# A change to a kernel

A Trainium2 kernel in raw Bass. Each change is traced through the code before it is run; then its result is given, and at the end why.

## The inputs

From the reference program:

~~~python
kernel_name = 'mk_vit_tower_cls_d1_tok_img1024_r4_911b40'
~~~

The reference program's inputs, by name, type and shape:

~~~text
x: float32 [32, 3, 256, 256]
cls_tok: float32 [1, 1, 256]
L0_tok_scharr: float32 [2, 1, 3, 3]
L0_attn_W1: float32 [256, 1024]
L0_attn_b1: float32 [1024]
L0_attn_W2: float32 [256, 256]
L0_attn_b2: float32 [256]
L0_attn_gamma: float32 [256]
L0_attn_beta: float32 [256]
L0_ffn_r1_w: float32 [128, 262]
L0_ffn_r1_b: float32 [128]
L0_ffn_r2_w: float32 [32, 128]
L0_ffn_w_up: float32 [32, 1024, 256]
L0_ffn_w_down: float32 [32, 256, 512]
L0_ffn_a_up: float32 [16, 256, 256]
L0_ffn_a_down: float32 [16, 256, 128]
~~~

## The kernel

This version passes the check below. Parts that the changes do not touch are left out, as marked.

~~~python
from contextlib import ExitStack
import numpy as np
import concourse.bass as bass
from concourse import mybir
P = 128
C3 = 3
D = 256
R = 256
S = R + 1
H = 16
DH = D // H
NE = 32
HID = 128
NST = 8
INTER = 512
AINTER = 128
# ... lines 17 to 20 left out
GRAY = (0.2989, 0.587, 0.114)
# ... lines 22 to 31 left out
CMV = CMK + 256
CBE = CMV + 512
CLE = CBE + 128
CIE = CLE + 128
# ... lines 36 to 43 left out
CBH = CP1 + 2
CRS = CBH + 128
CQM = CRS + 1
CE2 = CQM + 8
NC_ = CE2 + 2
def constants(nb):
# ... lines 50 to 67 left out
    c[:, CBE:CBE + 128] = e[:, None] == e[None, :]
    c[:, CLE:CLE + 128] = (e[:, None] == e[None, :]) & (ch[:, None] < ch[None, :])
# ... lines 70 to 84 left out
    c[:, CBH:CBH + 128] = -0.5 * c[:, CBE:CBE + 128]
# ... lines 86 to 88 left out
def build(nc, x, cls_rows, w1, b1uv, b1qk, w2, b2, gb, taps, r1w, r1s, r1b, r2w, wexp, consts, out,
          NB=32, CAP=321):
    f32, f32r, bf16, i32 = mybir.dt.float32, mybir.dt.float32r, mybir.dt.bfloat16, mybir.dt.int32
# ... lines 92 to 94 left out
    JN = NB // 4
    CH = JN * S
    ctx = ExitStack()
    with ctx:
# ... lines 99 to 101 left out
        def sem(name):
            assert name not in names
            names.add(name)
# ... lines 105 to 110 left out
        cst = sb("cst", [P, NC_])
        ident = cst[:, CI:CI + 128]
# ... lines 113 to 116 left out
        slot_token = sb("slot_token", [P, 3 * NE], i32)
# ... lines 118 to 146 left out
        ps_all = ctx.enter_context(nc.psum_tensor("ps_s", [P, 2, 2, 2, D], f32))
        ps_s = [ps_all[:, i] for i in range(2)]
# ... lines 149 to 180 left out
        with nc.Block() as block:
            loads = [
                (cst[:, :], consts), (w1f, w1.rearrange("(k p) n -> p k n", p=P)), (w2f, w2.rearrange("(k p) n -> p k n", p=P)),
# ... lines 184 to 211 left out
            def _(dve):
                tally = [0]
                def link(ins):
                    tally[0] += 1
                    ins.then_inc(su_dve, 1)
                    dve.wait_ge(su_dve, tally[0])
# ... lines 218 to 221 left out
                link(nc.vector.tensor_scalar(ve["z"][:, 0:1], mv["z"][:, 0, 1:2], LN_EPS, None, ALU.add))
# ... lines 223 to 225 left out
                for kt in range(2):
                    nc.vector.tensor_scalar(betaf[:, kt, :], ident, 0.0, gbf[:, 2 + kt:3 + kt], ALU.mult, ALU.add)
# ... lines 228 to 233 left out
                for dy in range(3):
                    for f in range(2):
                        shift = cst[0:3 * HB, CSH + 32 * dy:CSH + 32 * dy + 32]
# ... lines 237 to 239 left out
                        else:
                            last = nc.vector.scalar_tensor_tensor(band[:, f, :], shift, tap, band[:, f, :], ALU.mult, ALU.add)
# ... lines 242 to 246 left out
                nc.vector.tensor_tensor(uvp[:, 0, :], ps_f[1][:, :], b1uv_sb[:, :], ALU.add)
                link(nc.vector.tensor_tensor(bias2[:, :], ps_av[0][:, 0:256], b2f, ALU.add))
                dve.wait_ge(su_act, 1)
                for a in range(2):
                    nc.vector.tensor_scalar(kc[:, a, :], cst[:, CMK + 128 * a:CMK + 128 * a + 128], qkcf[:, 2 + a, 0:1], None, ALU.mult)
                    nc.vector.tensor_scalar(qc[:, a, :], cst[:, CQM:CQM + 8], qkcf[:, a, 0:1], None, ALU.mult)
                    nc.vector.tensor_scalar(bk4[:, 2 * a:2 * a + 2], b1qk_sb[:, 2:4], cst[:, CE2 + a:CE2 + a + 1], None, ALU.mult)
                dve.wait_ge(su_pool, 2)
                link(nc.vector.tensor_tensor(
                    vcf[0:96, :].rearrange("p (e c x) -> p e c x", e=2, c=8)[:, :, :, 0:DH],
                    cst[0:96, CMV:CMV + 512].rearrange("p (e c x) -> p e c x", e=2, c=8)[:, :, :, 0:DH],
# ... lines 258 to 262 left out
                nc.vector.tensor_scalar(r1st[:, :], r1st[:, :], cst[0:96, CRS:CRS + 1], None, ALU.mult)
                dve.wait_ge(su_act, 2)
                link(nc.vector.tensor_tensor(ccv[0:32, :].rearrange("p (h d) -> p h d", d=DH),
                                             uvc[0:32, 256:512].rearrange("p (h d) -> p h d", d=DH),
                                             sccf[0:32, :].unsqueeze(2).to_broadcast([32, H, DH]), ALU.mult))
            @block.tensor
            def _(pe):
# ... lines 270 to 274 left out
                for m in range(4):
                    for kt in range(2):
                        last = nc.tensor.matmul(ps_s[0][:, 0, 0, 32 * m:32 * m + 32], w1f[:, kt, 512 + 128 * m:640 + 128 * m],
# ... lines 278 to 289 left out
            def _(act):
                act.wait_ge(su_pe, 2)
                act.wait_ge(loaded, 16 * len(loads))
                for m in range(4):
                    nc.scalar.activation(qkcf[:, m, :], ps_s[0][:, 0, 0, 32 * m:32 * m + 32], ACT.Silu, bias=b1qk_sb[:, m:m + 1])
# ... lines 295 to 369 left out
        def _(pe):
# ... lines 371 to 387 left out
            def proj_qk(n, m, kind, unit):
# ... lines 389 to 391 left out
                for a in range(2):
                    col = 512 + 256 * kind + 128 * a
                    for kt in range(2):
                        last = mm3(bank(unit)[:, 256 * a:256 * a + 256],
                                   (w1s[:, 0, kt, col:col + 128], w1s[:, 1, kt, col:col + 128]),
# ... lines 397 to 416 left out
            def score(n, r, m, t):
# ... lines 418 to 421 left out
                for kt in range(2):
                    for j in range(4):
                        last = nc.tensor.matmul(ps_s[j // 2][:, j % 2, kt, :], k2[r % 2][32 * j:32 * j + 32, e, a, kt * 128:kt * 128 + 128],
# ... lines 425 to 519 left out
        def _(act):
            def body(n, r):
                a, b, c, d, e, gm = n + 2, n + 1, n, n - 1, n - 2, n + 3
                def silu_scores(t):
                    act.wait_ge(scores, 4 * c + t + 1)
                    wait(act, av_ps, 4 * (c - 1) + t + 1)
                    for i in range(2):
                        nc.scalar.activation(at[:, t, 2 * i:2 * i + 2, :, 0:R].rearrange("p j k q -> p (j k) q"),
                                             ps_s[i][:, :, :, :].rearrange("p j k q -> p (j k) q"), ACT.Silu).then_inc(attn, 1)
# ... lines 529 to 532 left out
                def silu_q():
                    act.wait_ge(qk_ps, 2 * b + 1)
                    for t in range(2):
                        last = nc.scalar.activation(q2[(r + 1) % 2][:, t, :], bank("B1")[:, 256 * t:256 * t + 256], ACT.Silu,
                                                    bias=b1qk_sb[:, t:t + 1])
                    last.then_inc(qk_act, 1)
                def silu_k():
                    act.wait_ge(qk_ps, 2 * b + 2)
                    for t in range(2):
                        for par in range(2):
                            last = nc.scalar.activation(k2[(r + 1) % 2][:, par, t, :], bank("B2")[:, 256 * t:256 * t + 256], ACT.Silu,
                                                        bias=bk4[:, 2 * par + t:2 * par + t + 1], scale=cst[:, CE2 + par:CE2 + par + 1])
# ... lines 545 to 574 left out
                if has(gm):
                    act.wait_ge(x_loaded, 32 * (gm + 1))
                    wait(act, gray_out, 16 * gm)
                    nc.scalar.activation(g[:, :, :], xb[:, :, 0, :], ACT.Copy,
                                         scale=float(np.float32(GRAY[0]) / 2)).then_inc(gray_a, 1)
# ... lines 580 to 614 left out
        def _(dve):
            def norm_stats(src, k, done_bn, done_stat, done_ve, eps, m):
# ... lines 617 to 623 left out
                if done_ve is not None:
                    nc.vector.tensor_scalar(ve[k][:, :], mv[k][:, :, 1], eps, None, ALU.add).then_inc(done_ve, 1)
# ... lines 626 to 633 left out
            def body(n, r):
                a, b, c, d, e, gm = n + 2, n + 1, n, n - 1, n - 2, n + 3
                def edges(hf):
# ... lines 637 to 639 left out
                    nc.vector.tensor_tensor(h0[:, hf, :], edge[:, hf, 0, :], edge[:, hf, 1, :], ALU.add).then_inc(h0_done, 1)
# ... lines 641 to 647 left out
                def biased(hf):
                    dve.wait_ge(uv_ps, 2 * b + hf + 1)
                    wait(dve, uv_act, 2 * b + hf - 1)
                    nc.vector.tensor_tensor(uvp[:, hf, :], bank(("B3", "B4")[hf])[:, :], b1uv_sb[:, :], ALU.add).then_inc(uv_sum, 1)
# ... lines 652 to 668 left out
                if has(gm):
                    dve.wait_ge(gray_a, gm + 1)
                    nc.vector.scalar_tensor_tensor(g[:, :, :], xb[:, :, 1, :], float(np.float32(GRAY[1]) / 2), g[:, :, :],
                                                   ALU.mult, ALU.add).then_inc(gray_sum, 1)
# ... lines 673 to 676 left out
                if has(gm):
                    dve.wait_ge(gray_sum, 2 * gm + 1)
                    nc.vector.scalar_tensor_tensor(g[:, :, :], xb[:, :, 2, :], float(np.float32(GRAY[2]) / 2), g[:, :, :],
                                                   ALU.mult, ALU.add).then_inc(gray_sum, 1)
                if has(d):
# ... lines 682 to 685 left out
                    nc.vector.tensor_tensor(h2[:, :, :], bank("D3")[:, :].rearrange("p (a q) -> p a q", a=2), h0b[(r - 1) % 4][:, :, :],
                                            ALU.add).then_inc(h2_done, 1)
# ... lines 688 to 704 left out
                if has(d):
# ... lines 706 to 710 left out
                    nc.vector.tensor_scalar(sq[:, :, 0:1], mv["x"][:, :, 1:2], float(D) / (D - 1), None, ALU.mult).then_inc(mean_sq, 1)
                    nc.vector.tensor_reduce(stats8[:, :, 2:3], xf[:, :, :], AX.X, ALU.min)
                    dve.wait_ge(mean_sq, d + 1)
                    nc.vector.tensor_tensor(sq[:, :, 1:2], sq[:, :, 1:2], mv["x"][:, :, 1:2], ALU.add).then_inc(var_sq, 1)
                if has(b):
                    biased(1)
                if has(d):
# ... lines 718 to 720 left out
                    for hf in range(2):
                        nc.vector.tensor_scalar(axf[:, hf, :], axf[:, hf, :], 1e-6, None, ALU.is_lt, ALU.add,
                                                accum_out=stats8[:, hf, 5:6])
                    dve.wait_ge(sq_root, d + 1)
                    nc.vector.tensor_copy(stats8[:, :, 1:2], sq[:, :, 0:1])
                    nc.vector.tensor_scalar(stats8[:, :, 4:5], sq[:, :, 1:2], float(D) ** 0.5, None, ALU.mult).then_inc(st_done, 1)
# ... lines 727 to 732 left out
        def _(pool):
# ... lines 734 to 736 left out
            def body(n, r):
# ... lines 738 to 747 left out
                if has(a):
                    pool.wait_ge(h0_done, 2 * a + 2)
                    wait(pool, h2_done, a - 3)
                    nc.gpsimd.tensor_tensor(h0b[(r + 2) % 4][:, :, :], h0[:, :, :],
                                            bias2[:, :].unsqueeze(1).to_broadcast([P, 2, D]), ALU.add).then_inc(h0b_done, 1)
# ... lines 753 to 797 left out
            def link(ins, value=None):
                tally[0] += 1
                assert value is None or value == tally[0], (value, tally[0])
                ins.then_inc(s, 1)
                eng.wait_ge(s, tally[0])
# ... lines 803 to 810 left out
        def tiles(k, n):
            return ps_s[k][:, :, :, :].rearrange("p a k q -> p (a k q)")[:, 0:n * NE].rearrange("p (t e) -> p t e", e=NE)
# ... lines 813 to 831 left out
        def _(dve):
# ... lines 833 to 837 left out
            nc.vector.tensor_tensor(clsr, h0[:, 1, :], bias2[:, :], ALU.add)
            dve.wait_ge(ct_pe, 1)
            link(nc.vector.tensor_tensor(y[B, 0, :].rearrange("p (c e d) -> p e c d", e=2, d=DH),
                                         ps_av[0][B, :].rearrange("p (e c x) -> p e c x", e=2, c=8)[:, :, :, 0:DH],
                                         ccv[B, :].rearrange("p (c e d) -> p e c d", e=2, d=DH), ALU.add))
# ... lines 843 to 845 left out
            link(nc.vector.tensor_scalar(ve["z"][B, 0:1], mv["z"][B, 0, 1:2], LN_EPS * S * S, None, ALU.add), 5)
# ... lines 847 to 853 left out
            link(nc.vector.tensor_tensor(h2[B, 0, :], ps_f[1][B, 0:256], clsr[B, :], ALU.add))
# ... lines 855 to 863 left out
            nc.vector.tensor_scalar(sq[B, 0, 0:1], mv["x"][B, 0, 1:2], float(D) / (D - 1), None, ALU.mult)
            link(nc.vector.tensor_tensor(sq[B, 0, 1:2], mv["x"][B, 0, 0:1], mv["x"][B, 0, 0:1], ALU.mult))
            link(nc.vector.tensor_tensor(sq[B, 0, 1:2], sq[B, 0, 1:2], mv["x"][B, 0, 1:2], ALU.add), SQ_)
            dve.wait_ge(ct_act, 1)
            link(nc.vector.tensor_scalar(axf[B, 0, :], axf[B, 0, :], 1e-6, None, ALU.is_lt, ALU.add, accum_out=stats8[B, 0, 5:6]))
            dve.wait_ge(ct_pool, 3)
            link(nc.vector.tensor_copy(stats8[B, 0, 1:2], sq[B, 0, 0:1]))
            link(nc.vector.tensor_scalar(stats8[B, 0, 4:5], sq[B, 0, 1:2], float(D) ** 0.5, None, ALU.mult), ST_)
            dve.wait_ge(ct_pe, 4)
            link(nc.vector.tensor_copy(xft[:, 0, :, 0:128], zps))
            dve.wait_ge(ct_pe, 5)
            nc.vector.tensor_tensor(xft[:, 1, :, 0:128], zps, xft[:, 0, :, 0:128].bitcast(f32), ALU.subtract)
            link(nc.vector.tensor_copy(stt[0:NST, 0:128], ps_av[0][0:NST, 0:128]), XT_)
            dve.wait_ge(ct_pe, 6)
            link(nc.vector.tensor_copy(pre_cls[:, :], ps_f[1][:, 256:384]), PRE_)
        @block.gpsimd
        def _(pool):
            pool.wait_ge(ct_dve, 5)
            nc.gpsimd.tensor_tensor(rs["z"][B, 0:1], ve["z"][B, 0:1], n05[B, 0:1], ALU.pow).then_inc(ct_pool, 1)
            pool.wait_ge(ct_dve, VH_)
            nc.gpsimd.tensor_scalar(ve["h"][B, 0:1], mv["h"][B, 0, 1:2], LN_EPS, None, ALU.add).then_inc(cls_var, 1)
            pool.wait_ge(cls_var, 1)
            nc.gpsimd.tensor_tensor(rs["h"][B, 0:1], ve["h"][B, 0:1], n05[B, 0:1], ALU.pow).then_inc(ct_pool, 1)
            pool.wait_ge(ct_dve, SQ_)
            nc.gpsimd.tensor_tensor(sq[B, 0, :], sq[B, 0, :], n05[B, 2:4], ALU.pow).then_inc(ct_pool, 1)
        @block.scalar
        def _(act):
            def gelu(c):
                act.wait_ge(hid_load[c], 16)
                nc.scalar.activation(hid[c][:, 0:TI * P], hid[c][:, 0:TI * P], ACT.Gelu, bias=r1b_c[:, 0:1]).then_inc(hid_act, 1)
            gelu(0)
            gelu(1)
            act.wait_ge(ct_dve, XF_)
            nc.scalar.activation(axf[B, 0, :], xf[B, 0, :], ACT.Abs).then_inc(ct_act, 1)
            gelu(2)
            gelu(3)
            act.wait_ge(ct_dve, PRE_)
            nc.scalar.activation(pre_cls[:, :], pre_cls[:, :], ACT.Gelu, bias=r1b_c[:, 0:1]).then_inc(hid_act, 1)
        @block.tensor
        def _(pe):
            def logits(c):
                pe.wait_ge(hid_act, c + 1)
                for i in range(TI):
                    q = 4 * i + c
                    nc.tensor.matmul(tiles(q // 32, 32)[:, q % 32, :], hid[c][:, i * P:(i + 1) * P], r2w_sb[:, :], start=True, stop=True)
            for t in range(4):
                last = nc.tensor.transpose(ps_av[0][B, 128 * t:128 * t + 128], clsav[:, t, :], ident)
            last.then_inc(ct_pe, 1)
            pe.wait_ge(ct_dve, Z_)
            for kt in range(2):
                last = nc.tensor.transpose(ps_f[0][:, 128 * kt:128 * kt + 128], z[:, 0, kt * 128:kt * 128 + 128], ident)
            last.then_inc(ct_pe, 1)
            logits(0)
            pe.wait_ge(ct_dve, ZT_)
            for kt in range(2):
                last = mm3(ps_f[1][:, 0:256], (zt[:, 0, kt, 0:128], zt[:, 1, kt, 0:128]), (w2s[:, 0, kt, :], w2s[:, 1, kt, :]), kt == 0, kt == 1)
            last.then_inc(ct_pe, 1)
            logits(1)
            pe.wait_ge(ct_dve, XF_)
            for kt in range(2):
                last = nc.tensor.transpose(ps_f[0][:, 128 * kt:128 * kt + 128], xf[:, 0, kt * 128:kt * 128 + 128], ident)
            last.then_inc(ct_pe, 1)
            pe.wait_ge(ct_dve, ST_)
            nc.tensor.transpose(ps_av[0][0:NST, 0:128], stats8[:, 0, :], ident).then_inc(ct_pe, 1)
            logits(2)
            pe.wait_ge(ct_dve, XT_)
            for kt in range(2):
                mm3(ps_f[1][:, 256:384], (r1ws[:, 0, kt, :], r1ws[:, 1, kt, :]), (xft[:, 0, kt, 0:128], xft[:, 1, kt, 0:128]), kt == 0, False)
            nc.tensor.matmul(ps_f[1][:, 256:384], r1st[:, :], stt[:, 0:128], start=False, stop=True).then_inc(ct_pe, 1)
            logits(3)
            pe.wait_ge(hid_act, 5)
            nc.tensor.matmul(ps_av[1][:, 0:NE], pre_cls[:, :], r2w_sb[:, :], start=True, stop=True)
        classes.close()
        ph1.close()
        WAU = 2 * 2 * INTER
        WDN = WAU + 2 * 2 * AINTER
        WCOL = WDN + 5 * D
        WMID = WDN // 2
        raw_stack = ExitStack()
        raw = [raw_stack.enter_context(nc.sbuf_tensor(f"raw{i}", [P, WCOL], f32)) for i in range(2)]
        up_load = [sem("up_load0"), sem("up_load1")]
        down_load = [sem("down_load0"), sem("down_load1")]
        router = ExitStack()
# ... lines 947 to 952 stand in the diff
        TINY = 2.0 ** -126
        ROUND = 1.5 * 2.0 ** 23
        H3 = 3 * NE
        pool_ = s2("shared", [P, 27712])
        def region(at_, shape, dt=f32):
            n = int(np.prod(shape[1:])) // (2 if dt == bf16 else 1)
            t = pool_[:, at_:at_ + n]
            t = t.bitcast(dt) if dt != f32 else t
            if len(shape) == 3:
                t = t.rearrange("p (a b) -> p a b", a=shape[1])
            return t
        Q32, Q16 = NQ * NE, NQ * NE // 2
        dlog, expd, rest, score_t = (region(Q32 * k, [P, NQ, NE]) for k in range(4))
        first, second, routed, sign_fs, hit, hit2 = (region(4 * Q32 + Q16 * k, [P, NQ, NE], bf16) for k in range(6))
# ... lines 967 to 973 stand in the diff
        at_hi = [region(2 * LO + HI * k, [P, NQ, H3], bf16) for k in range(2)]
        hi_pt = [region(2 * LO + 2 * HI + HP * k, [P, NQ, 2 * H3], bf16) for k in range(2)]
        assert ex0 + 4 * CH + SCA <= 27712 and 2 * LO + 2 * HI + 2 * HP <= 27712
        iota_b = s2("iota_b", [P, NE], bf16)
        iota_h = s2("iota_h", [P, H3], bf16)
        iota_l = s2("iota_l", [P, P], bf16)
        code2 = s2("code2", [P, NQ, 2], bf16)
        e_two = s2("e_two", [P, NQ, 2], bf16)
        hi_two = s2("hi_two", [P, 2, NQ, 2], bf16)
        lo_two = s2("lo_two", [P, 2, NQ, 2], bf16)
        top = s2("top", [P, NQ])
        gap = s2("gap", [P, NQ])
        gap_e = s2("gap_e", [P, NQ])
        den = s2("den", [P, NQ])
        pair = s2("pair", [P, NQ])
        who = s2("who", [P, 2, NQ])
        mine = s2("mine", [P, 2, NQ])
        ia = s2("ia", [P, 2, NQ], i32)
        ib = s2("ib", [P, 2, NQ], i32)
        slot1 = s2("slot1", [P, 2, NQ])
        slot_i = s2("slot_i", [P, 2, NQ], i32)
        vacant = s2("vacant", [P, H3])
# ... lines 996 to 1009 stand in the diff
        offset = s2("offset", [P, 1])
        groups = [(k, min(32, NT - 32 * k)) for k in range((NT + 31) // 32)]
        banks = [ps_av[0], ps_av[1], ps_f[0], ps_f[1]]
        iota_m = cst[:, CIE:CIE + NE].unsqueeze(1).to_broadcast([P, NQ, NE])
        se = score_e.rearrange("p (j s) -> p j s", s=S)
        def wide(t, n=NQ):
            return t.unsqueeze(2).to_broadcast([P, n, NE])
        def twos(t, w):
            return t.unsqueeze(2).to_broadcast([P, NQ, w // 2, 2])
        def row2(t, w):
            return t[:, :].rearrange("p (h z) -> p h z", z=2).unsqueeze(1).to_broadcast([P, NQ, w // 2, 2])
        def by2(t):
            return t.rearrange("p q (h z) -> p q h z", z=2)
        block_stack = ExitStack()
        block = block_stack.enter_context(nc.Block())
        rt_dve, d_ready, gap_ready, exp_done, gap_done, meta_ready, score_ready, clsk_ready = (sem(n) for n in (
            "rt_dve", "d_ready", "gap_ready", "exp_done", "gap_done", "meta_ready", "score_ready", "clsk_ready"))
        se_ps, secls_ps, se_act, se_ready, cand_set, counted, signs, totals, cut_set = (sem(n) for n in (
            "se_ps", "secls_ps", "se_act", "se_ready", "cand_set", "counted", "signs", "totals", "cut_set"))
        sign_done, x_act, x_dve, sum_ps, off_step, off_set, v_ready, kept_ready, vt_ps, vcls_ps = (sem(n) for n in (
            "sign_done", "x_act", "x_dve", "sum_ps", "off_step", "off_set", "v_ready", "kept_ready", "vt_ps", "vcls_ps"))
        hot_hi, hip_done, hot_done, inv_ps, meta_out = (sem(n) for n in ("hot_hi", "hip_done", "hot_done", "inv_ps", "meta_out"))
        @block.sync
        def _(sp):
            for m in range(2):
                sp.dma_start(raw[m][:, 0:WDN], wexp[m, :, 0:WDN]).then_inc(up_load[m], 16)
            sp.dma_start(raw[0][:, WDN:WCOL], wexp[0, :, WDN:WCOL]).then_inc(down_load[0], 16)
            sp.wait_ge(meta_ready, 1)
            for c in range(4):
                for hf in range(2):
                    sp.dma_start(by_image[c * JN:(c + 1) * JN, 1 + 128 * hf:129 + 128 * hf, D:ROW].rearrange("b p w -> p b w"),
                                 meta[:, 4 * hf + c:NT:8, :]).then_inc(meta_out, 16)
            sp.dma_start(by_image[:, 0, D:ROW], meta[B, NT, :]).then_inc(meta_out, 16)
            sp.wait_ge(meta_out, 144)
        @block.scalar
        def _(act):
            act.wait_ge(d_ready, 1)
            nc.scalar.activation(expd, dlog, ACT.Exp).then_inc(exp_done, 1)
            act.wait_ge(gap_ready, 1)
            nc.scalar.activation(gap_e[:, :], gap[:, :], ACT.Exp).then_inc(gap_done, 1)
            act.wait_ge(se_ps, 1)
            for b in range(2, 4):
# ... lines 1052 to 1072 stand in the diff
                    o, i = (t[:, 0:NT, 0:H3].rearrange("p (j f c) h -> p f j c h", f=2, c=4)[:, hf] for t in (hi_pt[k], at_hi[k]))
                    nc.scalar.activation(o, i, ACT.Copy, scale=cst[:, CP1 + hf:CP1 + hf + 1])
                nc.scalar.activation(hi_pt[k][:, NT, 0:H3], at_hi[k][:, NT, :], ACT.Copy, scale=0.0).then_inc(hip_done, 1)
        @block.tensor
        def _(pe):
            pe.wait_ge(score_ready, 1)
            for i in range(TI):
                last = nc.tensor.transpose(banks[i // 4][:, 128 * (i % 4):128 * (i % 4) + 128],
                                           score_t[:, 4 * i:4 * i + 4, :].rearrange("p c e -> p (c e)"), ident)
# ... lines 1082 to 1101 stand in the diff
                for i in range(half * TI // 2, (half + 1) * TI // 2):
                    at_ = S * (i // 2) + 1 + 128 * (i % 2)
                    last = nc.tensor.transpose(tiles(half, 32)[:, (4 * i) % 32:(4 * i) % 32 + 4, :].rearrange("p c e -> p (c e)"),
                                               weighed[:, at_:at_ + 128], ident)
                last.then_inc(vt_ps, 1)
            pe.wait_ge(kept_ready, 1)
            nc.tensor.matmul(ps_av[0][0:NB, 0:NE], clsk[:, 0:NB], cst[:, CBE:CBE + NE], start=True, stop=True).then_inc(vcls_ps, 1)
            cuts = (0, 33, NQ)
            for k in range(2):
                pe.wait_ge(hip_done, k + 1)
                for half in range(2):
                    pe.wait_ge(hot_done, 2 * k + half + 1)
                    for q in range(cuts[half], cuts[half + 1]):
                        last = nc.tensor.matmul(ps_f[0][:, 0:2 * H3], at_lo[k][:, q, :], hi_pt[k][:, q, :],
                                                start=k == 0 and q == 0, stop=k == 1 and q == NQ - 1)
            last.then_inc(inv_ps, 1)
        @block.vector
        def _(dve):
            tally = {}
            def link(ins, s=rt_dve):
                tally[s] = tally.get(s, 0) + 1
# ... lines 1123 to 1130 stand in the diff
            nc.vector.memset(mine[:, :, NT:NQ], 0.0)
            nc.vector.tensor_copy(iota_b[:, :], cst[:, CIE:CIE + NE])
            nc.vector.tensor_scalar(iota_h[:, :], cst[:, CIO:CIO + H3], -192.0, None, ALU.add)
            nc.vector.tensor_copy(iota_l[:, :], cst[:, CIO:CIO + P])
            link(nc.vector.tensor_copy(code2[:, :, :], cst[:, CTN:CTN + NQ].unsqueeze(2).to_broadcast([P, NQ, 2])))
            for k, n in groups:
                nc.vector.tensor_reduce(top[:, 32 * k:32 * k + n], tiles(k, n), AX.X, ALU.max)
            link(nc.vector.tensor_reduce(top[:, NT:NQ], ps_av[1][:, 0:NE], AX.X, ALU.max))
            for k, n in groups:
                nc.vector.tensor_tensor(dlog[:, 32 * k:32 * k + n, :], tiles(k, n), wide(top[:, 32 * k:32 * k + n], n), ALU.subtract)
            link(nc.vector.tensor_tensor(dlog[:, NT, :], ps_av[1][:, 0:NE], top[:, NT:NQ].to_broadcast([P, NE]), ALU.subtract), d_ready)
            link(nc.vector.scalar_tensor_tensor(hit, dlog, 0.0, iota_m, ALU.is_equal, ALU.mult))
            link(nc.vector.tensor_reduce(who[:, 0, :], hit, AX.X, ALU.min))
            link(nc.vector.tensor_copy(e_two[:, :, :], who[:, 0, :].unsqueeze(2).to_broadcast([P, NQ, 2])))
            link(nc.vector.tensor_tensor(by2(first), row2(iota_b, NE), twos(e_two[:, :, :], NE), ALU.is_equal))
            link(nc.vector.scalar_tensor_tensor(rest, first, -1e30, dlog, ALU.mult, ALU.add))
            link(nc.vector.tensor_reduce(gap[:, :], rest, AX.X, ALU.max), gap_ready)
            link(nc.vector.tensor_tensor(hit, rest, wide(gap[:, :]), ALU.is_equal))
            link(nc.vector.tensor_tensor(hit2, hit, iota_b[:, :].unsqueeze(1).to_broadcast([P, NQ, NE]), ALU.mult))
            link(nc.vector.tensor_reduce(who[:, 1, :], hit2, AX.X, ALU.min))
            link(nc.vector.tensor_copy(e_two[:, :, :], who[:, 1, :].unsqueeze(2).to_broadcast([P, NQ, 2])))
            link(nc.vector.tensor_tensor(by2(second), row2(iota_b, NE), twos(e_two[:, :, :], NE), ALU.is_equal))
            nc.vector.tensor_tensor(routed, first, second, ALU.add)
            dve.wait_ge(exp_done, 1)
            link(nc.vector.tensor_reduce(den[:, :], expd, AX.X, ALU.add))
            link(nc.vector.reciprocal(den[:, :], den[:, :]))
            link(nc.vector.tensor_tensor(expd, expd, wide(den[:, :]), ALU.mult))
            link(nc.vector.tensor_tensor(score_t, expd, routed, ALU.mult), score_ready)
            link(nc.vector.tensor_tensor(clsk[0:32, :].rearrange("p (c e) -> p c e", c=4),
                                         score_t[0:32, NT, :].unsqueeze(1).to_broadcast([32, 4, NE]),
                                         cst[0:32, CTK:CTK + 4].unsqueeze(2).to_broadcast([32, 4, NE]), ALU.mult), clsk_ready)
            dve.wait_ge(gap_done, 1)
            link(nc.vector.tensor_scalar(pair[:, :], gap_e[:, :], 1.0, None, ALU.add))
            link(nc.vector.reciprocal(pair[:, :], pair[:, :]))
            nc.vector.tensor_copy(meta[:, :, 0], pair[:, :])
            nc.vector.tensor_tensor(meta[:, :, 1], gap_e[:, :], pair[:, :], ALU.mult)
            link(nc.vector.tensor_scalar(meta[:, :, 2], who[:, 0, :], 64.0, None, ALU.add), meta_ready)
            nc.vector.tensor_tensor(sign_fs, first, second, ALU.subtract)
            dve.wait_ge(se_ps, 1)
            for b in range(2):
                last = nc.vector.tensor_copy(se[:, 2 * b:2 * b + 2, 1:S], banks[b][:, :].rearrange("p (j s) -> p j s", j=2))
            dve.wait_ge(secls_ps, 1)
# ... lines 1173 to 1197 stand in the diff
            for half in range(2):
                h0_, h1_ = half * CH // 2, (half + 1) * CH // 2
                link(nc.vector.scalar_tensor_tensor(weighed[:, h0_:h1_], rank[:, h0_:h1_], offset[:, 0:1], cand_x[:, h0_:h1_],
                                                    ALU.add, ALU.mult), v_ready)
            link(nc.vector.tensor_tensor(clsk[:, 0:NB].rearrange("p (c j) -> p c j", c=4),
                                         weighed.rearrange("p (j s) -> p j s", s=S)[:, :, 0].unsqueeze(1).to_broadcast([P, 4, JN]),
                                         cst[:, CTM:CTM + NB].rearrange("p (c j) -> p c j", c=4), ALU.mult), kept_ready)
            for g_, n in groups:
                dve.wait_ge(vt_ps, g_ + 1)
                q = slice(32 * g_, 32 * g_ + n)
                link(nc.vector.tensor_tensor(picked[:, q, :], tiles(g_, n), sign_fs[:, q, :], ALU.mult))
                nc.vector.tensor_reduce(mine[:, 0, q], picked[:, q, :], AX.X, ALU.max)
                nc.vector.tensor_reduce(mine[:, 1, q], picked[:, q, :], AX.X, ALU.min)
            dve.wait_ge(vcls_ps, 1)
            link(nc.vector.tensor_tensor(picked[0:NB, NT, :], ps_av[0][0:NB, 0:NE], sign_fs[0:NB, NT, :], ALU.mult))
            nc.vector.tensor_reduce(mine[0:NB, 0, NT:NQ], picked[0:NB, NT, :], AX.X, ALU.max)
            link(nc.vector.tensor_reduce(mine[0:NB, 1, NT:NQ], picked[0:NB, NT, :], AX.X, ALU.min))
            nc.vector.tensor_scalar(ia[:, 0, :], mine[:, 0, :], 1.0 / LEV, None, ALU.mult)
            nc.vector.tensor_scalar(ia[:, 1, :], mine[:, 1, :], -1.0 / LEV, None, ALU.mult)
            nc.vector.tensor_scalar(ib[:, 0, :], mine[:, 0, :], 2.0 ** 24, None, ALU.min)
            link(nc.vector.tensor_scalar(ib[:, 1, :], mine[:, 1, :], -2.0 ** 24, -1.0, ALU.max, ALU.mult))
            nc.vector.tensor_scalar(ia[:, :, :], ia[:, :, :], 15, None, ALU.arith_shift_right)
            link(nc.vector.tensor_scalar(ib[:, :, :], ib[:, :, :], LEV - 1, None, ALU.bitwise_and))
            link(nc.vector.tensor_tensor(slot1[:, :, :], ia[:, :, :], ib[:, :, :], ALU.add))
            link(nc.vector.scalar_tensor_tensor(slot_i[:, :, :], slot1[:, :, :], float(CAP), slot1[:, :, :], ALU.is_le, ALU.mult))
            nc.vector.tensor_scalar(ia[:, :, :], slot_i[:, :, :], 7, None, ALU.arith_shift_right)
            link(nc.vector.tensor_scalar(ib[:, :, :], slot_i[:, :, :], P - 1, None, ALU.bitwise_and))
            for k in range(2):
                nc.vector.scalar_tensor_tensor(hi_two[:, k, :, :], who[:, k, :].unsqueeze(2).to_broadcast([P, NQ, 2]), 3.0,
                                               ia[:, k, :].unsqueeze(2).to_broadcast([P, NQ, 2]), ALU.mult, ALU.add)
                last = nc.vector.tensor_copy(lo_two[:, k, :, :], ib[:, k, :].unsqueeze(2).to_broadcast([P, NQ, 2]))
            link(last)
            for k in range(2):
                link(nc.vector.tensor_tensor(by2(at_hi[k]), row2(iota_h, H3), twos(hi_two[:, k, :, :], H3), ALU.is_equal), hot_hi)
                nc.vector.tensor_tensor(by2(hi_pt[k][:, :, H3:2 * H3]), by2(at_hi[k]), twos(code2[:, :, :], H3), ALU.mult)
                for q0, q1 in ((0, 33), (33, NQ)):
                    nc.vector.tensor_tensor(by2(at_lo[k][:, q0:q1, :]), row2(iota_l, P)[:, q0:q1], twos(lo_two[:, k, :, :], P)[:, q0:q1],
                                            ALU.is_equal).then_inc(hot_done, 1)
            dve.wait_ge(inv_ps, 1)
            nc.vector.tensor_scalar(vacant[:, :], ps_f[0][:, H3:2 * H3], 0.0, None, ALU.is_equal)
            link(nc.vector.tensor_scalar(source[:, :], ps_f[0][:, H3:2 * H3], float(S), -float(S), ALU.mult, ALU.add))
            nc.vector.tensor_tensor(vacant[:, :], vacant[:, :], cst[:, CEM:CEM + H3], ALU.mult)
            link(nc.vector.tensor_tensor(source[:, :], source[:, :], ps_f[0][:, 0:H3], ALU.add))
            link(nc.vector.tensor_tensor(slot_token[:, :], source[:, :], vacant[:, :], ALU.add))
            link(nc.vector.memset(slot_token[0:1, 0:H3:3], NTOK))
        block_stack.close()
        router.close()
        CW = CAP + CAP % 2
        slot_tiles = [(s0, min(P, CW - s0)) for s0 in range(0, CW, P)]
        ST = len(slot_tiles)
        experts = ExitStack()
        def s3(name, shape, dt=f32):
            return experts.enter_context(nc.sbuf_tensor(name, shape, dt))
        whi = [s3(f"whi{i}", [P, WCOL], f32r) for i in range(2)]
        wlo = [s3(f"wlo{i}", [P, WCOL], f32r) for i in range(2)]
        xe = [s3(f"xe{i}", [P, ST, ROW]) for i in range(2)]
        xet = [s3(f"xet{i}", [P, 2, 2, CW], f32r) for i in range(2)]
        hs = [s3(f"hs{i}", [P, 2, 5, CW], f32r) for i in range(2)]
        sg = [s3(f"sg{i}", [P, CW]) for i in range(2)]
        hm = [s3(f"hm{i}", [P, CW]) for i in range(2)]
        ye = [s3(f"ye{i}", [P, ST, D]) for i in range(2)]
        weight = [s3(f"weight{i}", [P, ST]) for i in range(2)]
        is0 = [s3(f"is0{i}", [P, ST]) for i in range(2)]
        wd = [s3(f"wd{i}", [P, ST]) for i in range(2)]
        xe_load = [sem("xe_load0"), sem("xe_load1")]
        w_hi_up, w_hi_dn, w_lo_up, w_lo_dn, xet_ps, xet_hi, xet_done = (sem(n) for n in ("w_hi_up", "w_hi_dn", "w_lo_up", "w_lo_dn", "xet_ps", "xet_hi", "xet_done"))
        up_ps, gate_act, h_done, h_hi, h_lo, down_ps, ye_done = (sem(n) for n in ("up_ps", "gate_act", "h_done", "h_hi", "h_lo", "down_ps", "ye_done"))
        w_part, w_ready, added, tail_clear = (sem(n) for n in ("w_part", "w_ready", "added", "tail_clear"))
        UPP, DNP = 4, 2
        WPC = WDN // UPP
        up_piece = [(WPC * i, WPC * i + WPC) for i in range(UPP)]
        dn_piece = [(WDN + 640 * i, WDN + 640 * i + 640) for i in range(DNP)]
        def there(m):
            return not isinstance(m, int) or 0 <= m < NE
        def expert_steps(eng, body):
            for n in range(-1, 4):
                body(n, n % 2)
            with eng.Fori(0, (NE - 8) // 2) as i:
                for k in range(2):
                    body(i * 2 + (4 + k), k)
# ... lines 1278 to 1299 left out
        def _(pe):
            def up(n, r, j):
# ... lines 1302 to 1307 left out
                for part in range(2):
                    for kt in range(2):
                        if j < 4:
                            col = kt * 1024 + part * INTER + j * 128
                        else:
                            col = WAU + kt * 2 * AINTER + part * AINTER
                        last = mm3(ps_s[b][:, part, :, :].rearrange("p k q -> p (k q)")[:, 0:CW],
                                   (whi[r][:, col:col + 128], wlo[r][:, col:col + 128]),
                                   (xet[r][:, 0, kt, :], xet[r][:, 1, kt, :]), kt == 0, kt == 1)
                last.then_inc(up_ps, 1)
            def down(m, r, st):
# ... lines 1319 to 1327 left out
                for j in range(5):
                    col = WDN + j * D
                    last = mm3(ps_av[(ST * r + st) % 2][0:w, 0:D], (hs[r][:, 0, j, s0:s0 + w], hs[r][:, 1, j, s0:s0 + w]),
                               (whi[r][:, col:col + D], wlo[r][:, col:col + D]), j == 0, j == 4)
# ... lines 1332 to 1357 left out
        def _(act):
            def gate(n, r, j):
# ... lines 1360 to 1362 left out
                nc.scalar.activation(sg[b][:, :], ps_s[b][:, 0, :, :].rearrange("p k q -> p (k q)")[:, 0:CW], ACT.Silu).then_inc(gate_act, 1)
# ... lines 1364 to 1379 left out
            def weigh(m, r, st):
# ... lines 1381 to 1387 left out
                nc.scalar.activation(ye[r][0:w, st, :], ps_av[(ST * r + st) % 2][0:w, 0:D], ACT.Copy,
                                     scale=weight[r][0:w, st:st + 1]).then_inc(ye_done, 1)
# ... lines 1390 to 1420 left out
        def _(dve):
            def hidden(n, r, j):
# ... lines 1423 to 1427 left out
                o = ps_s[b][:, 1, :, :].rearrange("p k q -> p (k q)")[:, 0:CW]
# ... lines 1429 to 1445 left out
            def row_weight(m, r):
                dve.wait_ge(xe_load[r], load_count(m, r, 16 * ST))
                wait(dve, ye_done, ST * (m - 1))
                mine = cst[:, CIO + m:CIO + m + 1] if isinstance(m, int) else cst[:, bass.ds(m + CIO, 1)]
# ... lines 1450 to 1452 left out
                nc.vector.tensor_tensor(weight[r][:, :], is0[r][:, :], wd[r][:, :], ALU.add).then_inc(w_ready, 1)
# ... lines 1454 to 1488 left out
        def _(pool):
# ... lines 1490 to 1507 left out
            for m in range(NE):
                gather(m + 2)
                wait(pool, added, 16 * ST * m)
                for st, (s0, w) in enumerate(slot_tiles):
                    pool.wait_ge(ye_done, ST * m + st + 1)
                    nc.gpsimd.indirect_dma_start(
                        out=out, out_offset=bass.IndirectOffsetOnAxis(ap=slot_token[0:w, 3 * m + st:3 * m + st + 1], axis=0),
                        in_=ye[m % 2][0:w, st, :], in_offset=None, bounds_check=last_row, oob_is_err=True,
                        compute_op=ALU.add).then_inc(added, 16)
# ... lines 1517 to 1539 left out
def kernel(x, cls_tok, L0_tok_scharr, L0_attn_W1, L0_attn_b1, L0_attn_W2, L0_attn_b2, L0_attn_gamma, L0_attn_beta,
# ... lines 1541 to 1553 left out
    build(nc, *args, NB=nb, CAP=int(CAP_FACTOR * nb * S / NE))
    r = run_bass_kernel_spmd(nc, [arrays], core_ids=[0])
    return r.results[0]["out_rows"][0:nb * S].reshape(nb, S, D)
~~~

## The check

Each version is built for the chip and then run in the instruction-level simulator with its race detector on. The run must end, and the outputs must be finite and agree with the reference within bounds. A version can fail by a data race, a semaphore race, a deadlock, NaN or inf, wrong values, a read of memory that it has not written, or a refusal by the build. The simulator fills memory that was never written with NaN and refuses most reads of bytes that still belong to an earlier tile.

## Change 1, to the kernel above

~~~diff
--- before.py
+++ after.py
@@ -947,6 +947,7 @@
         def s2(name, shape, dt=f32):
             return router.enter_context(nc.sbuf_tensor(name, shape, dt))
         BITS = 30
+        TURNS = BITS // 2
         SCV = 1048
         SCA = CH - SCV
         LEV = 1 << 15
@@ -967,7 +968,7 @@
         ex0 = 4 * Q32 + 6 * Q16
         score_e, cand_x, rank, weighed = (region(ex0 + CH * k, [P, CH]) for k in range(4))
         score_a = region(ex0 + 4 * CH, [P, SCA])
-        junk_v, junk_a = weighed[:, 0:CH], rank[:, 0:SCA]
+        junk_a = [t[:, 0:SCA] for t in (rank, cand_x, weighed)]
         picked = expd
         LO, HI, HP = NQ * P // 2, NQ * H3 // 2, NQ * 2 * H3 // 2
         at_lo = [region(LO * k, [P, NQ, P], bf16) for k in range(2)]
@@ -996,14 +997,14 @@
         source = s2("source", [P, H3])
         meta = s2("meta", [P, NQ, ROW - D])
         clsk = s2("clsk", [P, P])
-        bits = s2("bits", [P, BITS], i32)
+        bits = s2("bits", [P, 3 * TURNS], i32)
         cut = s2("cut", [P, 1], i32)
-        cand = s2("cand", [P, 1], i32)
-        base = s2("base", [P, 1], i32)
+        cand = s2("cand", [P, 3], i32)
+        takef = s2("takef", [P, 3])
         takei = s2("takei", [P, 1], i32)
         cutf = s2("cutf", [P, 1])
-        cnt = s2("cnt", [P, 2])
-        cnt_a = s2("cnt_a", [P, 2])
+        cnt = s2("cnt", [P, 4])
+        cnt_a = s2("cnt_a", [P, 4])
         big_c = s2("big_c", [P, 2])
         one_c = s2("one_c", [P, 1])
         above_n = s2("above_n", [P, 2])
@@ -1052,21 +1053,23 @@
                 last = nc.scalar.activation(se[:, 2 * b:2 * b + 2, 1:S], banks[b][:, :].rearrange("p (j s) -> p j s", j=2), ACT.Copy)
             last.then_inc(se_act, 1)
             act.wait_ge(se_ready, 1)
-            for b in range(BITS - 1):
+            for b in range(TURNS - 1):
                 act.wait_ge(cand_set, b + 1)
-                nc.scalar.activation(junk_a, score_a, ACT.Sign, bias=cand[:, 0:1].bitcast(f32), scale=-1.0,
-                                     accum_out=cnt_a[:, 0:1]).then_inc(signs, 1)
+                for v in range(3):
+                    last = nc.scalar.activation(junk_a[v], score_a, ACT.Sign, bias=cand[:, v:v + 1].bitcast(f32), scale=-1.0,
+                                                accum_out=cnt_a[:, v:v + 1])
+                last.then_inc(signs, 1)
             act.wait_ge(cut_set, 1)
             nc.scalar.activation(weighed[:, SCV:CH], score_e[:, SCV:CH], ACT.Sign, bias=cutf[:, 0:1], scale=-1.0).then_inc(sign_done, 1)
             act.wait_ge(sign_done, 1)
             nc.scalar.activation(cand_x[:, SCV:CH], weighed[:, SCV:CH], ACT.Relu, bias=one_c[:, 0:1], scale=-float(LEV - 1),
-                                 accum_out=cnt_a[:, 1:2]).then_inc(x_act, 1)
+                                 accum_out=cnt_a[:, 3:4]).then_inc(x_act, 1)
             act.wait_ge(sum_ps, 1)
-            nc.scalar.activation(above_n[:, 0:1], ps_s[1][:, 0, 0, 2:3], ACT.Identity, bias=big_c[:, 0:1], scale=1.0 / LEV).then_inc(off_step, 1)
+            nc.scalar.activation(above_n[:, 0:1], ps_s[1][:, 0, 0, 5:6], ACT.Identity, bias=big_c[:, 0:1], scale=1.0 / LEV).then_inc(off_step, 1)
             act.wait_ge(off_step, 1)
             nc.scalar.activation(above_n[:, 1:2], above_n[:, 0:1], ACT.Identity, bias=big_c[:, 1:2]).then_inc(off_step, 1)
             act.wait_ge(off_step, 2)
-            nc.scalar.activation(offset[:, :], ps_s[1][:, 0, 0, 1:2], ACT.Identity, bias=above_n[:, 1:2]).then_inc(off_set, 1)
+            nc.scalar.activation(offset[:, :], ps_s[1][:, 0, 0, 4:5], ACT.Identity, bias=above_n[:, 1:2]).then_inc(off_set, 1)
             for k in range(2):
                 act.wait_ge(hot_hi, k + 1)
                 for hf in range(2):
@@ -1082,20 +1085,20 @@
             last.then_inc(se_ps, 1)
             pe.wait_ge(clsk_ready, 1)
             nc.tensor.matmul(ps_s[0][:, 0, 0, 0:JN], clsk[0:32, :], cst[0:32, CTJ:CTJ + JN], start=True, stop=True).then_inc(secls_ps, 1)
-            tot = ps_s[1][:, 0, 0, 0:1]
-            for b in range(BITS - 1):
+            tot = ps_s[1][:, 0, 0, 0:3]
+            for b in range(TURNS - 1):
                 pe.wait_ge(signs, b + 1)
-                nc.tensor.matmul(tot, cst[:, CBH:CBH + 128], cnt_a[:, 0:1], start=True, stop=False)
+                nc.tensor.matmul(tot, cst[:, CBH:CBH + 128], cnt_a[:, 0:3], start=True, stop=False)
                 pe.wait_ge(counted, b + 1)
-                nc.tensor.matmul(tot, cst[:, CBE:CBE + 128], cnt[:, 0:1], start=False, stop=True).then_inc(totals, 1)
-            pe.wait_ge(counted, BITS)
-            nc.tensor.matmul(tot, cst[:, CBE:CBE + 128], cnt[:, 0:1], start=True, stop=True).then_inc(totals, 1)
+                nc.tensor.matmul(tot, cst[:, CBE:CBE + 128], cnt[:, 0:3], start=False, stop=True).then_inc(totals, 1)
+            pe.wait_ge(counted, TURNS)
+            nc.tensor.matmul(tot, cst[:, CBE:CBE + 128], cnt[:, 0:3], start=True, stop=True).then_inc(totals, 1)
             pe.wait_ge(x_act, 1)
             pe.wait_ge(x_dve, 1)
-            for col, w in ((2, CBE), (1, CLE)):
+            for col, w in ((5, CBE), (4, CLE)):
                 o = ps_s[1][:, 0, 0, col:col + 1]
-                nc.tensor.matmul(o, cst[:, w:w + 128], cnt_a[:, 1:2], start=True, stop=False)
-                last = nc.tensor.matmul(o, cst[:, w:w + 128], cnt[:, 1:2], start=False, stop=True)
+                nc.tensor.matmul(o, cst[:, w:w + 128], cnt_a[:, 3:4], start=True, stop=False)
+                last = nc.tensor.matmul(o, cst[:, w:w + 128], cnt[:, 3:4], start=False, stop=True)
             last.then_inc(sum_ps, 1)
             for half in range(2):
                 pe.wait_ge(v_ready, half + 1)
@@ -1123,8 +1126,9 @@
                 ins.then_inc(s, 1)
                 dve.wait_ge(s, tally[s])
             nc.vector.memset(cut[:, :], 0)
-            for b in range(BITS):
-                nc.vector.memset(bits[:, b:b + 1], 1 << (BITS - 1 - b))
+            for b in range(TURNS):
+                for v in range(3):
+                    nc.vector.memset(bits[:, 3 * b + v:3 * b + v + 1], (v + 1) << (BITS - 2 - 2 * b))
             nc.vector.memset(big_c[:, 0:1], ROUND)
             nc.vector.memset(big_c[:, 1:2], -ROUND)
             nc.vector.memset(one_c[:, :], 1.0)
@@ -1173,25 +1177,25 @@
             link(nc.vector.tensor_copy(se[:, :, 0], ps_s[0][:, 0, 0, 0:JN]))
             dve.wait_ge(se_act, 1)
             nc.vector.tensor_scalar(score_a.bitcast(i32), score_e[:, SCV:CH].bitcast(i32), 1, None, ALU.bitwise_or).then_inc(se_ready, 1)
-            link(nc.vector.tensor_copy(cand[:, :], bits[:, 0:1]), cand_set)
-            for b in range(BITS):
-                n = SCV if b < BITS - 1 else CH
-                nc.vector.tensor_scalar(junk_v[:, 0:n], score_e[:, 0:n], cand[:, 0:1].bitcast(f32), None, ALU.is_ge, ALU.add,
-                                        accum_out=cnt[:, 0:1]).then_inc(counted, 1)
-                if b > 0:
-                    link(nc.vector.tensor_tensor(cut[:, :], cut[:, :], takei[:, :], ALU.bitwise_or))
-                if b < BITS - 1:
-                    link(nc.vector.tensor_tensor(base[:, :], cut[:, :], bits[:, b + 1:b + 2], ALU.bitwise_or))
+            link(nc.vector.tensor_copy(cand[:, :], bits[:, 0:3]), cand_set)
+            for b in range(TURNS):
+                n = SCV if b < TURNS - 1 else CH
+                for v in range(3):
+                    last = nc.vector.tensor_scalar(pool_[:, CH * v:CH * v + n], score_e[:, 0:n], cand[:, v:v + 1].bitcast(f32), None, ALU.is_ge, ALU.add,
+                                                   accum_out=cnt[:, v:v + 1])
+                last.then_inc(counted, 1)
                 dve.wait_ge(totals, b + 1)
-                need = float(CAP) - (0.5 * 4 * SCA if b < BITS - 1 else 0.0)
-                link(nc.vector.tensor_scalar(takei[:, :], ps_s[1][:, 0, 0, 0:1], need, float(1 << (BITS - 1 - b)), ALU.is_ge, ALU.mult))
-                if b < BITS - 1:
-                    link(nc.vector.tensor_tensor(cand[:, :], base[:, :], takei[:, :], ALU.bitwise_or), cand_set)
-            link(nc.vector.tensor_tensor(cut[:, :], cut[:, :], takei[:, :], ALU.bitwise_or))
+                need = float(CAP) - (0.5 * 4 * SCA if b < TURNS - 1 else 0.0)
+                link(nc.vector.tensor_scalar(takef[:, :], ps_s[1][:, 0, 0, 0:3], need, float(1 << (BITS - 2 - 2 * b)), ALU.is_ge, ALU.mult))
+                link(nc.vector.tensor_tensor(takef[:, 0:1], takef[:, 0:1], takef[:, 1:2], ALU.add))
+                link(nc.vector.tensor_tensor(takei[:, :], takef[:, 0:1], takef[:, 2:3], ALU.add))
+                link(nc.vector.tensor_tensor(cut[:, :], cut[:, :], takei[:, :], ALU.bitwise_or))
+                if b < TURNS - 1:
+                    link(nc.vector.tensor_tensor(cand[:, :], cut[:, 0:1].to_broadcast([P, 3]), bits[:, 3 * b + 3:3 * b + 6], ALU.bitwise_or), cand_set)
             link(nc.vector.tensor_scalar(cutf[:, :], cut[:, :].bitcast(f32), TINY, None, ALU.max), cut_set)
             link(nc.vector.tensor_scalar(cand_x[:, 0:SCV], score_e[:, 0:SCV], cutf[:, 0:1], float(LEV - 1), ALU.is_gt, ALU.mult))
             link(nc.vector.scalar_tensor_tensor(cand_x[:, 0:SCV], score_e[:, 0:SCV], cutf[:, 0:1], cand_x[:, 0:SCV], ALU.is_ge, ALU.add,
-                                                accum_out=cnt[:, 1:2]), x_dve)
+                                                accum_out=cnt[:, 3:4]), x_dve)
             dve.wait_ge(x_act, 1)
             link(nc.vector.tensor_tensor_scan(rank, cand_x, cand_x, 0.0, ALU.add, ALU.bypass))
             dve.wait_ge(off_set, 1)
~~~

### Trace

**Step 1. Hunks in order.**
- `TURNS = BITS // 2` gives 15.
- `junk_v` goes. `junk_a` becomes a list of three slices of 1008 columns, in `rank`, `cand_x` and `weighed`.
- `bits` becomes [P,45]; `cand` becomes [P,3]; `base` goes; `takef` [P,3] is new; `cnt` and `cnt_a` become [P,4].
- Scalar block: 14 turns of three Sign activations, one `signs` per turn. The x accumulator moves to column 3, and the PSUM reads move to columns 5 and 4.
- Tensor block: `tot` is columns 0:3 of `ps_s[1][:, 0, 0, ...]`, over 14 turns plus one, and the offset sums go to columns 5 and 4.
- Vector block: 45 memsets of `bits`, three counts per turn into `pool_[:, CH * v:CH * v + n]`, the `takef` chain, a broadcast OR into `cand`, and `cnt[:, 3:4]`.

**Step 2. Addresses.** CH = 8 * 257 = 2056, SCV = 1048, SCA = 1008. With NB = 32 there are 64 token tiles, so NQ = 65 as the 33/NQ cuts suggest (the NT line itself is left out). Q32 = 2080 and Q16 = 1040.
- dlog is 0..2080, expd 2080..4160, rest 4160..6240, score_t 6240..8320.
- The bf16 masks run 8320..14560, with sign_fs at 11440..12480.
- score_e is 14560..16616, cand_x 16616..18672, rank 18672..20728, weighed 20728..22784, score_a 22784..23792.

**Step 3. Does the vector junk hit live data?** At n = 1048 the writes are 0..1048, 2056..3104 and 4112..5160. At n = 2056 they are 0..2056, 2056..4112 and 4112..6168. They are disjoint among themselves and end below score_t at 6240.

So dlog, expd and rest must be dead. ScalarE reads dlog and writes expd in `nc.scalar.activation(expd, dlog, ACT.Exp).then_inc(exp_done, 1)`, and VectorE has passed `dve.wait_ge(exp_done, 1)`. The last reads of dlog (into `rest`), of rest (into `hit`) and of expd (into `score_t`) are all linked. `picked` rewrites expd only later, after the final `totals` wait. sign_fs is untouched.

**Step 4. Does the scalar junk hit live data?** The slices are the first 1008 columns of rank, cand_x and weighed, none used before the search. Turn b+1 rewrites them after `act.wait_ge(cand_set, b + 1)`. VectorE raises that only after `totals` of turn b, which follows `signs` of turn b.

After the last scalar turn, VectorE writes `cand_x[:, 0:SCV]`. It has by then waited `totals` 14, whose first matmul waited `signs` 14. ScalarE's later writes to weighed and cand_x start at column 1048, clear of 0..1008. The chain of semaphores orders all of it.

**Step 5. Semaphore counts.**
- `cand_set`: one initial increment plus one for b = 0..13, total 15. ScalarE waits 1..14.
- `signs`: 14 increments, waits 1..14.
- `counted`: 15 increments. The tensor engine waits 1..14, then `pe.wait_ge(counted, TURNS)`, which is 15.
- `totals`: 14 + 1, and VectorE waits `b + 1` up to 15.

Trip 0: cand_set 1, three Signs, signs 1, the matmul, counted 1, totals 1, then cand_set 2. Trip 7 has the same shape with 8 and 9. Trip 13 reads `bits[:, 42:45]`, the last three columns. Trip 14 builds no candidate. No wait asks for more than is given.

**Step 6. Is one increment per three instructions enough?** `last.then_inc(counted, 1)` and `last.then_inc(signs, 1)` sit on the third instruction. The Trainium skill's PSUM page gives ScalarE and VectorE strict FIFO queues and says that an engine-attached update fires on completion, so the third completion follows the first two. Their outputs, junk and accumulator columns alike, are disjoint, and no read-after-write lies between them.

**Step 7. Are cnt, cnt_a and cand overwritten too early?** The tensor engine reads both counters before `totals` b+1 fires. VectorE rewrites `cnt` and `cand` only after waiting on that. ScalarE rewrites `cnt_a` only after the following `cand_set`. Column 3 of each is written after the search and read after `x_act` and `x_dve`. Every column of 0:3 is written before the matmul reads it.

**Step 8. PSUM.** `tot` takes columns 0:3 with 3 fp32 outputs. A turn's group opens with start=True and closes with start=False, and nothing opens between them in that bank. The skill says that `first_mm` clears bits over the whole bank but not the data. The column 5 group is finished before the column 4 group starts, and both come after the last `tot` read could matter: `x_dve` follows the final `takef`.

Could VectorE read the bank while a matmul writes it? The next matmul needs `signs`, which needs `cand_set` after the linked `takef` read. The final one needs `counted` 15, issued later still. No bank conflict arises. Column 5 carries CBE and feeds `above_n`; column 4 carries CLE and feeds `offset`, matching the old 2 and 1.

**Step 9. Arithmetic of two bits a turn.** `bits` holds (v+1) << (28 - 2b): 2^28, 2^29 and 3 * 2^28 at b = 0, and 1, 2, 3 at b = 14. The largest is 0x30000000, exact in fp32 and within a positive int32.

Counts fall as candidates rise, so the three tests give k ones, and the sum is k * 2^(28-2b) with k in 0..3. The cut has zeros in those two bits, so the OR adds exactly. The float sum converts exactly to `takei`. Top value 0x3FFFFFFF, the same range as 30 single bits.

**Step 10. Does the Sign count stay exact?** `score_a` has its low bit set, so candidates must be even. Scalar turns end at b = 13 with step 4, so every candidate is a multiple of 4 and no tie occurs. `CBH` is -0.5 of CBE, and `need` subtracts 0.5 * 4 * SCA for b < 14. Turn 14, with odd candidates, counts all 2056 columns on VectorE against the full CAP. This agrees.

**Step 11. Operand legality.** `takef` reads one PSUM tensor and writes fp32 SBUF. `takei` is an fp32 sum stored as int32, a form also used by `slot_token`. The candidate OR takes int32 on all three sides, with a step-0 source, which raw-bit mode passes unchanged. Each dependent instruction of the chain goes through `link`, which supplies the semaphore wait that the skill's VectorE page asks of a same-engine read after write.

**Step 12. Leftovers.** `junk_v` and `base` appear nowhere else in the printed router block. SBUF growth is about a hundred bytes; the total cannot be formed from the printed lines.

**Step 13. Weighing.** Nothing found breaks order, values or legality. The riskiest new access is the vector junk over dlog, expd and rest; it is closed by `dve.wait_ge(exp_done, 1)`, the linked reads before the search, and the end at 6168 below 6240. The forecast is that the version passes.

Verdict before the run: it passes the check (chance of passing: 92 in 100).

### Result

The version passed the check. It also gave the right result on a Trainium2 chip.

## Why change 1 passed

A near version failed with a data race:

~~~text
RaceCondition: Single-core race (core 0)
WRITE(shared) without proper synchronization with prior op WRITE(shared) which is DVE instruction #1883, but this WRITE is only synchronized with DVE instructions through #1882.
Prior Instruction I-6430 : DVE TensorScalarPtr wait:S[cand_set]>=1 out=[dt.float32@shared_set+20728:[[27712, 128], [1, 1048]], dt.float32@cnt_set:[[4, 128], [1, 1]]] in=[dt.float32@shared_set+14560:[[27712, 128], [1, 1048]], dt.float32@cand_set:[[3, 128], [1, 1]]] op0=AluOpType.is_ge reverse0=False op1=AluOpType.add reverse1=False apply_transpose=False is_tensor_scalar_addr=False is_scalar_tensor_tensor=False is_tensor_tensor_scan=False negate_second_output=False 
[cut]
~~~

From that version to this one:

~~~diff
--- before.py
+++ after.py
@@ -969,5 +969,5 @@
         score_e, cand_x, rank, weighed = (region(ex0 + CH * k, [P, CH]) for k in range(4))
         score_a = region(ex0 + 4 * CH, [P, SCA])
-        junk_v, junk_a = weighed[:, 0:CH], rank[:, 0:SCA]
+        junk_a = [t[:, 0:SCA] for t in (rank, cand_x, weighed)]
         picked = expd
         LO, HI, HP = NQ * P // 2, NQ * H3 // 2, NQ * 2 * H3 // 2
@@ -1057,5 +1057,5 @@
                 act.wait_ge(cand_set, b + 1)
                 for v in range(3):
-                    last = nc.scalar.activation(junk_a, score_a, ACT.Sign, bias=cand[:, v:v + 1].bitcast(f32), scale=-1.0,
+                    last = nc.scalar.activation(junk_a[v], score_a, ACT.Sign, bias=cand[:, v:v + 1].bitcast(f32), scale=-1.0,
                                                 accum_out=cnt_a[:, v:v + 1])
                 last.then_inc(signs, 1)
@@ -1182,5 +1182,5 @@
                 n = SCV if b < TURNS - 1 else CH
                 for v in range(3):
-                    last = nc.vector.tensor_scalar(junk_v[:, 0:n], score_e[:, 0:n], cand[:, v:v + 1].bitcast(f32), None, ALU.is_ge, ALU.add,
+                    last = nc.vector.tensor_scalar(pool_[:, CH * v:CH * v + n], score_e[:, 0:n], cand[:, v:v + 1].bitcast(f32), None, ALU.is_ge, ALU.add,
                                                    accum_out=cnt[:, v:v + 1])
                 last.then_inc(counted, 1)
~~~

The easiest place to break is the discarded output of three back-to-back counts. The near version sent all three VectorE counts of a turn to `junk_v[:, 0:n]`, with nothing waiting between them.

Its message shows the prior write: `shared_set+20728`, 1048 columns, accumulator in column 0 of `cnt_set`, after `cand_set>=1`. 20728 is the start of `weighed`, and the zero offset means v = 0. The later write is cut off; likely it is the v = 1 count, since it is synchronized only through DVE #1882, one short of #1883. The deciding rule comes from the message: two DVE writes to the same bytes need a wait or an explicit drain between them, even if nobody reads the bytes.

Here `pool_[:, CH * v:CH * v + n]` separates them: 0, 2056 and 4112, each at most 2056 columns, ending at 6168. dlog, expd and rest there are dead by then. The next turn reuses the slices only after `dve.wait_ge(totals, b + 1)`, which depends on `counted` from the third count.

ScalarE had the same shape with one `junk_a`; `junk_a[v]` separates it. Whether that would have been reported alone is not run.

The kernel before change 1 made one count per turn, followed by `totals` and linked instructions, so its single `junk_v` was protected.

The trace in hindsight. The forecast was right. Steps 3, 4 and 6 decided it: step 3 calls the vector slices "disjoint among themselves", step 4 gives ScalarE three separate regions, and step 6 says the outputs are "disjoint". Step 6 names only read-after-write; the near version's message shows write-after-write, which the same disjointness closes.

Recounted: the slices end at 1048, 3104 and 5160 in turns 0 to 13 and at 2056, 4112 and 6168 in turn 14, all below 6240; `cand_set` totals 15.

Step 2 inferred NQ = 65 with the NT line left out; the message's offsets 14560 and 20728 agree with it. The pass settles the doubts over semaphore counts and operand legality in the simulator, and the chip run gave the right result.

To carry over. When one instruction with a throwaway output becomes several in a row on VectorE or on ScalarE, check that each has its own junk bytes, or a wait or an explicit drain between, and that the borrowed bytes are dead.
